# Start-up of the decoder's attention stage: first tokens and query weights loaded in pieces, low-part weight splits moved from GpSimd to the Vector engine

A Trainium2 kernel in raw Bass, reviewed for correctness before it was run.

## The reference

~~~python
import numpy as np
import jax
import jax.numpy as jnp
def _softmax(x, axis=-1):
    return jax.nn.softmax(x, axis=axis)
def _gelu(x):
    return jax.nn.gelu(x, approximate=True)
def _silu(x):
    return jax.nn.silu(x)
def _sigmoid(x):
    return jax.nn.sigmoid(x)
def _layernorm(x, axis=-1, eps=1e-05):
    m = jnp.mean(x, axis=axis, keepdims=True)
    v = jnp.var(x, axis=axis, keepdims=True)
    return (x - m) / jnp.sqrt(v + eps)
def _scatter_add(tgt, idx, src, axis=0):
    return tgt.at[idx].add(src)
def _segment_sum(src, seg, n):
    return jax.ops.segment_sum(src, seg, n)
kernel_name = 'mk_decoder_preln_d1_seqx_r4_d7a339'
def setup_inputs(seed: int=0):
    np.random.seed(seed)
    _w = jnp.asarray
    def _rec_inputs():
        import jax
        import jax.numpy as jnp
        _rk = jax.random.key(seed)
        x = 0.0003765 + 1 * jax.random.normal(jax.random.fold_in(_rk, 1), (8, 256, 512), jnp.float32)
        _lenS = 256 - jax.random.randint(jax.random.fold_in(_rk, 7), (8,), 0, max(1, 256 // 4) + 1, jnp.int32)
        _lenS2 = 256 - jax.random.randint(jax.random.fold_in(_rk, 8), (8,), 0, max(1, 256 // 4) + 1, jnp.int32)
        _ctx_2048P = jax.random.normal(jax.random.fold_in(_rk, 11), (8, 16, 512), jnp.float32)
        _ctx_2048c = jax.random.dirichlet(jax.random.fold_in(_rk, 511), 0.3 * jnp.ones((16,), jnp.float32), (8, 256))
        _ctx_2048t = jnp.einsum('bsk,bkd->bsd', _ctx_2048c, _ctx_2048P)
        _ctx_2048t = _ctx_2048t * jax.lax.rsqrt(jnp.mean(jnp.square(_ctx_2048t)) + 1e-12) * 0.953939
        ctx_2048 = -0.000292821 + 1.00034 * (_ctx_2048t + 0.3 * jax.random.normal(jax.random.fold_in(_rk, 611), (8, 256, 512), jnp.float32))
        return (x, ctx_2048)
    x, ctx_2048 = _rec_inputs()
    def _L0_attn_setup():
        import jax, jax.numpy as jnp
        import numpy as np
        HID = 512
        HEADS = 16
        HD = HID // HEADS
        EPS = 1e-06
        def _heads(x, b, s):
            return x.reshape(b, s, HEADS, HD).transpose(0, 2, 1, 3)
        key = jax.random.key(seed)
        ks = jax.random.split(key, 9)
        s = 1.0 / np.sqrt(HID)
        return {'hidden_states': jax.random.normal(ks[0], (4, 1024, HID), jnp.float32), 'q_w': jax.random.normal(ks[1], (HID, HID), jnp.float32) * s, 'q_b': jnp.zeros((HID,), jnp.float32), 'k_w': jax.random.normal(ks[2], (HID, HID), jnp.float32) * s, 'k_b': jnp.zeros((HID,), jnp.float32), 'v_w': jax.random.normal(ks[3], (HID, HID), jnp.float32) * s, 'v_b': jnp.zeros((HID,), jnp.float32), 'o_w': jax.random.normal(ks[4], (HID, HID), jnp.float32) * s, 'o_b': jnp.zeros((HID,), jnp.float32)}
    _L0_attn_all = _L0_attn_setup()
    _L0_attn_in = {k: v for k, v in _L0_attn_all.items() if k in ('q_w', 'q_b', 'k_w', 'k_b', 'v_w', 'v_b', 'o_w', 'o_b')}
    del _L0_attn_all
    def _L0_xattn_setup():
        import jax, jax.numpy as jnp
        import numpy as np
        key = jax.random.key(seed)
        k1, k2, k3, k4, k5 = jax.random.split(key, 5)
        B, D_MODEL, L = (2, 256, 512)
        HEAD_DIM = 8
        H = D_MODEL // HEAD_DIM
        return {'k': jax.random.normal(k1, (B, D_MODEL, L), dtype=jnp.float32), 'v': jax.random.normal(k2, (B, D_MODEL, L), dtype=jnp.float32), 'q': jax.random.normal(k3, (B, D_MODEL, L), dtype=jnp.float32), 'ssm_kernel': jax.random.normal(k4, (H, L), dtype=jnp.float32), 'D': jax.random.normal(k5, (H,), dtype=jnp.float32), 'head_dim': HEAD_DIM}
    _L0_xattn_all = _L0_xattn_setup()
    _L0_xattn_in = {k: v for k, v in _L0_xattn_all.items() if k in ('ssm_kernel', 'D')}
    del _L0_xattn_all
    def _L0_ffn_setup():
        import jax, jax.numpy as jnp
        import numpy as np
        NUM_EXPERTS = 16
        TOP_K = 4
        N_GROUP = 4
        TOPK_GROUP = 2
        SCALING = 2.5
        def _route(x, gate_weight, expert_bias):
            logits = x @ gate_weight.T
            scores = jax.nn.sigmoid(logits)
            biased = scores + expert_bias[None, :]
            T = x.shape[0]
            gsz = NUM_EXPERTS // N_GROUP
            grp = biased.reshape(T, N_GROUP, gsz)
            top2, _ = jax.lax.top_k(grp, 2)
            group_scores = top2.sum(-1)
            _, gidx = jax.lax.top_k(group_scores, TOPK_GROUP)
            gmask = jax.nn.one_hot(gidx, N_GROUP, dtype=scores.dtype).sum(1)
            emask = jnp.repeat(gmask, gsz, axis=1)
            masked = jnp.where(emask > 0, biased, -jnp.inf)
            _, sel = jax.lax.top_k(masked, TOP_K)
            w = jnp.take_along_axis(scores, sel, axis=1)
            w = w / (w.sum(-1, keepdims=True) + 1e-20)
            return (w * SCALING, sel)
        def _moe(x, w, sel, gate_proj, up_proj, down_proj):
            cw = (jax.nn.one_hot(sel, NUM_EXPERTS, dtype=x.dtype) * w[..., None]).sum(1)
            def body(acc, inp):
                g, u, d, we = inp
                y = jax.nn.silu(x @ g.T) * (x @ u.T) @ d.T
                return (acc + we[:, None] * y, None)
            out, _ = jax.lax.scan(body, jnp.zeros_like(x), (gate_proj, up_proj, down_proj, cw.T))
            return out
        key = jax.random.key(seed)
        ks = jax.random.split(key, 9)
        B, S, H, I = (2, 256, 512, 256)
        w = lambda k, shape: jax.random.normal(k, shape, jnp.float32) * 0.02
        return {'hidden_states': jax.random.normal(ks[0], (B, S, H), jnp.float32), 'gate_weight': w(ks[1], (NUM_EXPERTS, H)), 'expert_bias': jnp.zeros((NUM_EXPERTS,), jnp.float32), 'gate_proj': w(ks[2], (NUM_EXPERTS, I, H)), 'up_proj': w(ks[3], (NUM_EXPERTS, I, H)), 'down_proj': w(ks[4], (NUM_EXPERTS, H, I)), 'shared_gate': w(ks[5], (I, H)), 'shared_up': w(ks[6], (I, H)), 'shared_down': w(ks[7], (H, I))}
    _L0_ffn_all = _L0_ffn_setup()
    _L0_ffn_in = {k: v for k, v in _L0_ffn_all.items() if k in ('gate_weight', 'expert_bias', 'gate_proj', 'up_proj', 'down_proj', 'shared_gate', 'shared_up', 'shared_down')}
    del _L0_ffn_all
    return {'x': x, 'ctx_2048': ctx_2048, 'L0_attn_q_w': _L0_attn_in['q_w'], 'L0_attn_q_b': _L0_attn_in['q_b'], 'L0_attn_k_w': _L0_attn_in['k_w'], 'L0_attn_k_b': _L0_attn_in['k_b'], 'L0_attn_v_w': _L0_attn_in['v_w'], 'L0_attn_v_b': _L0_attn_in['v_b'], 'L0_attn_o_w': _L0_attn_in['o_w'], 'L0_attn_o_b': _L0_attn_in['o_b'], 'L0_xattn_ssm_kernel': _L0_xattn_in['ssm_kernel'], 'L0_xattn_D': _L0_xattn_in['D'], 'L0_ffn_gate_weight': _L0_ffn_in['gate_weight'], 'L0_ffn_expert_bias': _L0_ffn_in['expert_bias'], 'L0_ffn_gate_proj': _L0_ffn_in['gate_proj'], 'L0_ffn_up_proj': _L0_ffn_in['up_proj'], 'L0_ffn_down_proj': _L0_ffn_in['down_proj'], 'L0_ffn_shared_gate': _L0_ffn_in['shared_gate'], 'L0_ffn_shared_up': _L0_ffn_in['shared_up'], 'L0_ffn_shared_down': _L0_ffn_in['shared_down']}
def reference(x, ctx_2048, L0_attn_q_w, L0_attn_q_b, L0_attn_k_w, L0_attn_k_b, L0_attn_v_w, L0_attn_v_b, L0_attn_o_w, L0_attn_o_b, L0_xattn_ssm_kernel, L0_xattn_D, L0_ffn_gate_weight, L0_ffn_expert_bias, L0_ffn_gate_proj, L0_ffn_up_proj, L0_ffn_down_proj, L0_ffn_shared_gate, L0_ffn_shared_up, L0_ffn_shared_down):
    import jax
    import jax.numpy as jnp
    def _L0_attn_ref(hidden_states, q_w, q_b, k_w, k_b, v_w, v_b, o_w, o_b):
        import jax, jax.numpy as jnp
        import numpy as np
        HID = 512
        HEADS = 16
        HD = HID // HEADS
        EPS = 1e-06
        def _heads(x, b, s):
            return x.reshape(b, s, HEADS, HD).transpose(0, 2, 1, 3)
        b, s, _ = hidden_states.shape
        q = _heads(hidden_states @ q_w.T + q_b, b, s)
        k = _heads(hidden_states @ k_w.T + k_b, b, s)
        v = _heads(hidden_states @ v_w.T + v_b, b, s)
        qp = jax.nn.elu(q) + 1.0
        kp = jax.nn.elu(k) + 1.0
        kv = jnp.einsum('bhsd,bhse->bhde', kp, v)
        z = jnp.einsum('bhsd,bhd->bhs', qp, kp.sum(axis=2))[..., None]
        attn = jnp.einsum('bhsd,bhde->bhse', qp, kv) / (z + EPS)
        out = attn.transpose(0, 2, 1, 3).reshape(b, s, HID)
        return out @ o_w.T + o_b
    def _L0_xattn_ref(k, v, q, ssm_kernel, D, head_dim):
        import jax, jax.numpy as jnp
        import numpy as np
        B, HD, L = k.shape
        H = HD // head_dim
        fft_size = 2 * L
        k_ = k.reshape(B, H, head_dim, L)
        v_ = v.reshape(B, H, head_dim, L)
        q_ = q.reshape(B, H, head_dim, L)
        kv = jnp.einsum('bhil,bhjl->bijhl', k_, v_)
        kv_f = jnp.fft.rfft(kv, n=fft_size)
        kernel_f = jnp.fft.rfft(ssm_kernel, n=fft_size)
        y = jnp.fft.irfft(kv_f * kernel_f, n=fft_size)[..., :L]
        out = y + kv * D[None, None, None, :, None]
        out = jnp.einsum('bijhl,bhil->bjhl', out, q_)
        out = jnp.transpose(out, (0, 2, 1, 3)).reshape(B, H * head_dim, L)
        return out.astype(k.dtype)
    def _L0_ffn_ref(hidden_states, gate_weight, expert_bias, gate_proj, up_proj, down_proj, shared_gate, shared_up, shared_down):
        import jax, jax.numpy as jnp
        import numpy as np
        NUM_EXPERTS = 16
        TOP_K = 4
        N_GROUP = 4
        TOPK_GROUP = 2
        SCALING = 2.5
        def _route(x, gate_weight, expert_bias):
            logits = x @ gate_weight.T
            scores = jax.nn.sigmoid(logits)
            biased = scores + expert_bias[None, :]
            T = x.shape[0]
            gsz = NUM_EXPERTS // N_GROUP
            grp = biased.reshape(T, N_GROUP, gsz)
            top2, _ = jax.lax.top_k(grp, 2)
            group_scores = top2.sum(-1)
            _, gidx = jax.lax.top_k(group_scores, TOPK_GROUP)
            gmask = jax.nn.one_hot(gidx, N_GROUP, dtype=scores.dtype).sum(1)
            emask = jnp.repeat(gmask, gsz, axis=1)
            masked = jnp.where(emask > 0, biased, -jnp.inf)
            _, sel = jax.lax.top_k(masked, TOP_K)
            w = jnp.take_along_axis(scores, sel, axis=1)
            w = w / (w.sum(-1, keepdims=True) + 1e-20)
            return (w * SCALING, sel)
        def _moe(x, w, sel, gate_proj, up_proj, down_proj):
            cw = (jax.nn.one_hot(sel, NUM_EXPERTS, dtype=x.dtype) * w[..., None]).sum(1)
            def body(acc, inp):
                g, u, d, we = inp
                y = jax.nn.silu(x @ g.T) * (x @ u.T) @ d.T
                return (acc + we[:, None] * y, None)
            out, _ = jax.lax.scan(body, jnp.zeros_like(x), (gate_proj, up_proj, down_proj, cw.T))
            return out
        B, S, H = hidden_states.shape
        x = hidden_states.reshape(-1, H)
        w, sel = _route(x, gate_weight, expert_bias)
        out = _moe(x, w, sel, gate_proj, up_proj, down_proj)
        shared = jax.nn.silu(x @ shared_gate.T) * (x @ shared_up.T) @ shared_down.T
        return (out + shared).reshape(B, S, H)
    x = x + _L0_attn_ref(_layernorm(x, axis=-1), L0_attn_q_w, L0_attn_q_b, L0_attn_k_w, L0_attn_k_b, L0_attn_v_w, L0_attn_v_b, L0_attn_o_w, L0_attn_o_b)
    x = x + _L0_xattn_ref(ctx_2048, ctx_2048, _layernorm(x, axis=-1), L0_xattn_ssm_kernel, L0_xattn_D, 8)
    x = x + _L0_ffn_ref(_layernorm(x, axis=-1), L0_ffn_gate_weight, L0_ffn_expert_bias, L0_ffn_gate_proj, L0_ffn_up_proj, L0_ffn_down_proj, L0_ffn_shared_gate, L0_ffn_shared_up, L0_ffn_shared_down)
    return x
_drawn_inputs = setup_inputs
def setup_inputs(seed=0):
    import zlib
    import numpy as np
    out = dict(_drawn_inputs(seed))
    spreads = {'L0_attn_q_b': (0.0, 2.0),
     'L0_attn_k_b': (0.0, 2.0),
     'L0_attn_v_b': (0.0, 0.1),
     'L0_attn_o_b': (0.0, 0.1),
     'L0_ffn_expert_bias': (0.0, 0.8)}
    factors = {'L0_attn_q_w': 8.0,
     'L0_attn_k_w': 3.405,
     'L0_ffn_gate_weight': 8.0,
     'L0_ffn_gate_proj': 8.0,
     'L0_ffn_up_proj': 8.0,
     'L0_ffn_down_proj': 8.0,
     'L0_ffn_shared_gate': 8.0,
     'L0_ffn_shared_up': 8.0,
     'L0_ffn_shared_down': 8.0}
    for name, (base, spread) in spreads.items():
        noise = np.random.default_rng([zlib.crc32(name.encode()), seed]).standard_normal(out[name].shape)
        drawn = base * np.exp(spread * noise) if base else spread * noise
        out[name] = jnp.asarray(drawn.astype(out[name].dtype))
    for name, factor in factors.items():
        out[name] = (out[name] * factor).astype(out[name].dtype)
    return out
~~~

## The kernel before

This version passed the check below.

Parts that the change does not touch are left out, as marked.

~~~python
from contextlib import ExitStack
import numpy as np
import concourse.bass as bass
from concourse import mybir
F32 = mybir.dt.float32
F32R = mybir.dt.float32r
I32 = mybir.dt.int32
U32 = mybir.dt.uint32
ALU = mybir.AluOpType
ACT = mybir.ActivationFunctionType
AX_X = mybir.AxisListType.X
AX_XY = mybir.AxisListType.XY
P = 128
B, S, D = 8, 256, 512
NT = B * S // P
TPB = S // P
DC = D // P
HEADS, HD = 16, 32
CH, CD = 32, 8
NPAIR = CD * (CD + 1) // 2
GPD = P // HD
NE, I_FF = 16, 256
IC = I_FF // P
TOPK = 4
SLOT_T = 4
SLOT = SLOT_T * P
NSLOT = B * S * TOPK // SLOT + NE - 1
NFULL = B * S * TOPK // SLOT
NROW = NSLOT * SLOT
NCOL = NROW // P
LN_EPS = 1e-5
ATT_EPS = 1e-6
BIG = 3.0e38
KPAD = P - 1 + D
WRAP = 3
YROW = WRAP + CD
YGAP = 64
def decoder_program(nc, x, ctx2, qwT, kwT, vwT, owT, q_b, k_b, v_b, o_b, ssm, dskip, gateT, ebias,
                    gu_w, dn_w, c_ident, c_block, c_head, c_lt4, c_tri, c_free, c_slotk,
                    c_tok, out):
    with ExitStack() as ctx:
        def sb(name, shape, dt=F32):
            return ctx.enter_context(nc.sbuf_tensor(name, shape, dt))
        def sem(name):
            return ctx.enter_context(nc.semaphore(name))
        def sb_twice(name, shape):
            with nc.sbuf_tensor(f"{name}_rounded", shape, F32R) as rounded:
                pass
            return sb(name, shape), rounded
        kpad_d = nc.dram_tensor("kpad_d", (CH, KPAD + 1), F32).ap()
        xs_d = nc.dram_tensor("xs_d", (B * S + SLOT, D + NE), F32).ap()
        PS = ctx.enter_context(nc.psum_tensor("PS", [P, 8, 512], F32))
        X = sb("X", [P, NT, D])
# ... lines 54 to 57 left out
        LB = DC * B
# ... lines 59 to 65 left out
        QY, QYr = sb_twice("QY", [P, DC, B, S])
        wstage = QY[:].rearrange("p c b s -> p (c b s)").rearrange("p (w c n) -> p w c n", w=4, c=DC)
        st1 = ExitStack()
        def sb1(name, shape, dt=F32):
            return st1.enter_context(nc.sbuf_tensor(name, shape, dt))
        WH = sb1("WH", [P, 4, DC, D], F32R)
        WL = sb1("WL", [P, 4, DC, D], F32R)
# ... lines 73 to 92 left out
        KV = sb1("KV", [P, DC, P + GPD])
        dn = sb1("dn", [P, TPB * HEADS])
        rd = sb1("rd", [P, TPB * HEADS])
        at = sb1("at", [P, TPB, D])
        aTh = sb1("aTh", [P, DC, S], F32R)
        aTl = sb1("aTl", [P, DC, S], F32R)
        xo = xn[1]
        kpad = prod[0][:].rearrange("p c b n -> p (c b n)")[0:CH, 0:KPAD + 1]
        dsk = sb1("dsk", [CH, 1])
        ssm_in = sem("ssm_in")
        kpad_done, kpad_out = sem("kpad_done"), sem("kpad_out")
        tz_in = [sem(f"toeplitz_in{k}") for k in range(2)]
        c2_in = [sem(f"context_in{k}") for k in range(2)]
        consts_in = sem("consts_in")
        x_in = [sem(f"x_in{i}") for i in range(3)]
        w_in = [sem(f"w_in{i}") for i in range(4)]
        memsets = sem("memsets")
        w_hi = sem("w_hi")
        w_lo = sem("w_lo")
        ko_lo = sem("ko_lo")
        bn = [sem(f"ln{i}_bn") for i in range(2)]
        mvs = [sem(f"ln{i}_mv") for i in range(2)]
        ves = [sem(f"ln{i}_ve") for i in range(2)]
        rss = [sem(f"ln{i}_rstd") for i in range(2)]
        xns = [sem(f"ln{i}_xn") for i in range(2)]
        trs = [sem(f"ln{i}_transposed") for i in range(2)]
        xT_hi, xT_lo = sem("xT_hi"), sem("xT_lo")
        nqb_done, km_done = sem("nqb_done"), sem("km_done")
        q_ps, q_neg, q_act, qp_done = sem("q_ps"), sem("q_neg"), sem("q_act"), sem("qp_done")
        k_ps, kt_done, k_act, kp_done = sem("k_ps"), sem("kt_done"), sem("k_act"), sem("kp_done")
        v_ps, v_done = sem("v_ps"), sem("v_done")
        kv_ps, kv_done = sem("kv_ps"), sem("kv_done")
        att_ps, dn_done, rd_done, at_done = sem("att_ps"), sem("dn_done"), sem("rd_done"), sem("at_done")
        aT_ps, aT_hi, aT_lo = sem("aT_ps"), sem("aT_hi"), sem("aT_lo")
# ... lines 127 to 160 left out
            pe.wait_ge(y_read[k], 2 * i)
            for c in chunks:
                for m in range(c + 1):
                    mm = pe.matmul(PS[:, DC * k + c].rearrange("p (b n) -> p b n", n=YGAP)[:, :, 0:NPAIR],
                                   Tz[k][:, (c - m) * P:(c - m + 1) * P], prod[k][:, m], start=(m == 0), stop=(m == c))
                mm.then_inc(conv_ps[k], 1)
        @block_.sync
        def _(sp):
            def load_x(a, b, i):
                sp.dma_start(X[:, TPB * a:TPB * b], x[a:b].rearrange("b (t p) n -> p (b t) n", p=P)).then_inc(x_in[i], 16)
            def load_w(i, w):
                sp.dma_start(wstage[:, i], w.rearrange("(c p) n -> p c n", p=P)).then_inc(w_in[i], 16)
            load_x(0, 1, 0)
            sp.dma_start(ident[:], c_ident).then_inc(x_in[0], 16)
            load_w(0, qwT)
            load_w(1, kwT)
            sp.dma_start(qb[:], q_b).then_inc(consts_in, 16)
            sp.dma_start(kb[:], bcast_rows(k_b)).then_inc(consts_in, 16)
            sp.dma_start(vb[:], bcast_rows(v_b)).then_inc(consts_in, 16)
            sp.dma_start(ob[:], bcast_rows(o_b)).then_inc(consts_in, 16)
            sp.dma_start(block[:], c_block).then_inc(consts_in, 16)
            sp.dma_start(headm[:], c_head).then_inc(consts_in, 16)
            load_w(2, vwT)
            load_x(1, 2, 1)
            load_w(3, owT)
            load_x(2, B, 2)
            sp.wait_ge(memsets, 1)
            sp.dma_start(kpad[:, P - 1:KPAD], ssm).then_inc(ssm_in, 16)
# ... lines 189 to 210 left out
        def rstd_last(pool, t):
            wait_apart(pool, mvs[1], TPB * (B - 1) + t + 1)
            nc.gpsimd.tensor_scalar(ve[1][:, t:t + 1], mv[1][:, t:t + 1, 1], LN_EPS, None, ALU.add).then_inc(ves[1], 1)
            pool.wait_ge(ves[1], B + t)
            nc.gpsimd.tensor_tensor(rs[1][:, t:t + 1], ve[1][:, t:t + 1], nhalf[:, 0:1], ALU.pow).then_inc(rss[1], 1)
        @block_.gpsimd
        def _(pool):
            nc.gpsimd.memset(kpad[:], 0.0).then_inc(memsets, 1)
            nc.gpsimd.memset(nhalf[:], -0.5).then_inc(memsets, 1)
            nc.gpsimd.memset(v1[:, :, :, P:P + 1], 1.0).then_inc(memsets, 1)
            pool.wait_ge(memsets, 3)
            rstd(pool, 0, 0)
            pool.wait_ge(w_hi, 2)
            nc.gpsimd.tensor_tensor(WL[:, 1], wstage[:, 1], WH[:, 1].bitcast(F32), ALU.subtract).then_inc(ko_lo, 1)
            rstd(pool, 0, 1)
            pool.wait_ge(w_hi, 4)
            nc.gpsimd.tensor_tensor(WL[:, 3], wstage[:, 3], WH[:, 3].bitcast(F32), ALU.subtract).then_inc(ko_lo, 1)
            pool.wait_ge(ssm_in, 32)
            nc.gpsimd.tensor_tensor(kpad[:, P - 1:P], kpad[:, P - 1:P], dsk[:], ALU.add).then_inc(kpad_done, 1)
            wait_apart(pool, kpad_out, 16)
            products(pool, 0, 0)
            with pool.Fori(1, B - 1) as b:
                rstd(pool, 0, b + 1)
                rstd(pool, 1, b - 1)
            pool.wait_ge(qp_done, B)
            products(pool, 0, 1)
            rstd(pool, 1, B - 2)
            products(pool, 1, 0)
            for t in range(TPB):
                rstd_last(pool, t)
        @block_.scalar
        def _(act):
            def split_hi(i):
                act.wait_ge(w_in[i], 16)
                act.activation(WH[:, i], wstage[:, i], ACT.Copy).then_inc(w_hi, 1)
            def x_hi(b):
                for t in range(TPB):
                    act.wait_ge(trs[0], TPB * b + t + 1)
                    act.activation(xTh[:, :, t * P:(t + 1) * P], PS[:, 6 + t].rearrange("p (c n) -> p c n", c=DC),
                                   ACT.Copy).then_inc(xT_hi, 1)
            def q_evac(b):
                for c in range(DC):
# ... lines 253 to 262 left out
            def a_hi(b):
                for t in range(TPB):
                    act.wait_ge(aT_ps, TPB * b + t + 1)
                    act.activation(aTh[:, :, t * P:(t + 1) * P], PS[:, 6 + t].rearrange("p (c n) -> p c n", c=DC),
                                   ACT.Copy).then_inc(aT_hi, 1)
            def qy_evac(b, banks=(6, 7), tiles=range(TPB)):
                for t in tiles:
                    wait_apart(act, trs[1], TPB * b + t + 1)
                    act.activation(QY[:, :, b, t * P:(t + 1) * P], PS[:, banks[t]].rearrange("p (c n) -> p c n", c=DC),
                                   ACT.Copy).then_inc(qy_done, 1)
            def step(b, first=False, last=False):
                q_evac(b)
                if not (isinstance(b, int) and b < 2):
                    qy_evac(b - 2)
                k_evac(b)
                if not first:
                    a_hi(b - 1)
                if not last:
                    x_hi(b + 1)
            split_hi(0)
            x_hi(0)
            for i in range(1, 4):
                split_hi(i)
            act.wait_ge(nqb_done, 1)
            step(0, first=True)
            step(1)
            with act.Fori(2, B - 1) as b:
                step(b)
            step(B - 1, last=True)
            a_hi(B - 1)
            qy_evac(B - 2, banks=(4, 5))
            qy_evac(B - 1, tiles=(0,))
        @block_.vector
        def _(dve):
            def ln_stats(ln, b):
                for t in range(TPB):
                    if ln == 0:
                        i = b if isinstance(b, int) and b < 2 else 2
                        wait_apart(dve, x_in[i], 32 if i == 0 else 16)
                    else:
                        wait_apart(dve, x1_done, TPB * b + t + 1)
                    dve.bn_stats(stt[ln][:, t], X[:, TPB * b + t]).then_inc(bn[ln], 1)
                    wait_apart(dve, bn[ln], TPB * b + t + 1)
                    dve.bn_aggr(mv[ln][:, t], stt[ln][:, t]).then_inc(mvs[ln], 1)
            def ln_norm(ln, b):
                dve.wait_ge(rss[ln], b + 1)
                dve.wait_ge(trs[ln], TPB * b)
                for t in range(TPB):
                    dve.tensor_scalar(xn[ln][:, t], X[:, TPB * b + t], mv[ln][:, t, 0:1], rs[ln][:, t:t + 1],
                                      ALU.subtract, ALU.mult).then_inc(xns[ln], 1)
            def x_lo(b):
                for t in range(TPB):
                    dve.wait_ge(xT_hi, TPB * b + t + 1)
                    dve.tensor_tensor(xTl[:, :, t * P:(t + 1) * P], PS[:, 6 + t].rearrange("p (c n) -> p c n", c=DC),
                                      xTh[:, :, t * P:(t + 1) * P].bitcast(F32), ALU.subtract).then_inc(xT_lo, 1)
            def qp(b):
                dve.wait_ge(q_act, (DC + 1) * (b + 1))
# ... lines 320 to 337 left out
            def kv_mask(b):
                dve.wait_ge(kv_ps, b + 1)
                for h in range(2):
                    ps = PS[:, 4 + h, 0:2 * (P + 1)].rearrange("p (c n) -> p c n", c=2)
                    dve.tensor_tensor(KV[:, 2 * h:2 * h + 2, 0:P], ps[:, :, 0:P],
                                      block[:].unsqueeze(1).broadcast_to([P, 2, P]), ALU.mult).then_inc(kv_done, 1)
                    dve.tensor_tensor(KV[:, 2 * h:2 * h + 2, P:], ps[:, :, P:P + 1].broadcast_to([P, 2, GPD]),
                                      headm[:].unsqueeze(1).broadcast_to([P, 2, GPD]), ALU.mult).then_inc(kv_done, 1)
            def att_norm(b):
                dve.wait_ge(att_ps, TPB * (b + 1))
# ... lines 348 to 360 left out
            def a_lo(b):
                for t in range(TPB):
                    dve.wait_ge(aT_hi, TPB * b + t + 1)
                    dve.tensor_tensor(aTl[:, :, t * P:(t + 1) * P], PS[:, 6 + t].rearrange("p (c n) -> p c n", c=DC),
                                      aTh[:, :, t * P:(t + 1) * P].bitcast(F32), ALU.subtract).then_inc(aT_lo, 1)
            def x_add(b):
                for t in range(TPB):
# ... lines 368 to 383 left out
                k_phi(b)
                v_bias(b)
                if not first:
                    x_add(b - 1)
                kv_mask(b)
                if not last:
                    x_lo(b + 1)
                if not first:
                    ln_stats(1, b - 1)
                    if last:
                        att_norm(b)
                    ln_norm(1, b - 1)
            ln_stats(0, 0)
            ln_norm(0, 0)
            def w_lo_part(i):
                dve.wait_ge(w_hi, i + 1)
                dve.tensor_tensor(WL[:, i], wstage[:, i], WH[:, i].bitcast(F32), ALU.subtract).then_inc(w_lo, 1)
            w_lo_part(0)
            x_lo(0)
            dve.wait_ge(consts_in, 16 * 6)
            dve.tensor_scalar(nqb[:], qb[:], -1.0, None, ALU.mult).then_inc(nqb_done, 1)
            w_lo_part(2)
            dve.wait_ge(memsets, 3)
            step(0, first=True)
            step(1)
            with dve.Fori(2, B - 1) as b:
                step(b)
            step(B - 1, last=True)
            a_lo(B - 1)
            for t in range(TPB):
                dve.tensor_tensor(X[:, TPB * (B - 1) + t], X[:, TPB * (B - 1) + t], ob[:], ALU.add).then_inc(xo_done, 1)
            for t in range(TPB):
                i = TPB * (B - 1) + t
                dve.wait_ge(xo_done, i + 1)
                dve.wait_ge(o_ps, i + 1)
# ... lines 419 to 425 left out
                dve.tensor_scalar(xn[1][:, t], X[:, i], mv[1][:, t, 0:1], rs[1][:, t:t + 1],
                                  ALU.subtract, ALU.mult).then_inc(xns[1], 1)
        @block_.tensor
        def _(pe):
            def transpose_tiles(src, banks, done, tiles=range(TPB)):
                for t in tiles:
                    for c in range(DC):
                        last = pe.transpose(PS[:, banks + t, c * P:(c + 1) * P], src[:, t, c * P:(c + 1) * P], ident[:])
                    last.then_inc(done, 1)
            def t1(b):
                pe.wait_ge(xns[0], TPB * (b + 1))
                if not (isinstance(b, int) and b <= 1):
                    pe.wait_ge(xo_done, TPB * (b - 1))
                transpose_tiles(xn[0], 6, trs[0])
            def qproj(b):
                pe.wait_ge(xT_hi, TPB * (b + 1))
                pe.wait_ge(xT_lo, TPB * (b + 1))
                pe.wait_ge(kv_done, 4 * b)
                for c in range(DC):
                    o = PS[:, 4 + c // 2, (c % 2) * S:(c % 2 + 1) * S]
                    for hc in range(DC):
                        w = (0, hc, slice(c * P, (c + 1) * P))
                        mm = three_pass(pe, o, WH[(slice(None),) + w], WL[(slice(None),) + w], xTh[:, hc], xTl[:, hc],
                                        hc == 0, hc == DC - 1)
                    mm.then_inc(q_ps, 1)
            def token_proj(i, srch, srcl, bank, done):
                for t in range(TPB):
                    for c in range(DC):
                        ts = slice(t * P, (t + 1) * P)
                        mm = three_pass(pe, PS[:, bank + t], srch[:, c, ts], srcl[:, c, ts], WH[:, i, c], WL[:, i, c],
                                        c == 0, c == DC - 1)
                    mm.then_inc(done, 1)
            def att_t(b, last=False):
                pe.wait_ge(at_done, 2 * TPB * (b + 1))
                if last:
                    pe.wait_ge(qy_done, TPB * (b - 1))
                    pe.wait_ge(xo_done, TPB * b)
                else:
                    pe.wait_ge(qy_done, TPB * b)
                transpose_tiles(at, 6, aT_ps)
# ... lines 466 to 478 left out
            def att(b):
                pe.wait_ge(kv_done, 4 * (b + 1))
                pe.wait_ge(qp_done, b + 1)
                for t in range(TPB):
                    for c in range(DC):
                        o = PS[:, 2 * t + c // 2, (c % 2) * (P + GPD):(c % 2 + 1) * (P + GPD)]
                        mm = pe.matmul(o, qpT[:, c, t * P:(t + 1) * P], KV[:, c], start=True, stop=True)
                    mm.then_inc(att_ps, 1)
            def t2(b):
                pe.wait_ge(xns[1], TPB * (b + 1))
                pe.wait_ge(xo_done, TPB * (b + 1))
                pe.wait_ge(xT_lo, TPB * (b + 3) if not isinstance(b, int) else TPB * min(b + 3, B))
                transpose_tiles(xn[1], 6, trs[1])
            def step(b, first=False, last=False):
                qproj(b)
                if not (isinstance(b, int) and b < 2):
                    t2(b - 2)
                pe.wait_ge(ko_lo, 1)
                pe.wait_ge(at_done, 2 * TPB * b)
                token_proj(1, xTh, xTl, 0, k_ps)
                if not first:
                    att_t(b - 1)
                pe.wait_ge(w_lo, 2)
                token_proj(2, xTh, xTl, 2, v_ps)
                if not first:
                    pe.wait_ge(ko_lo, 2)
                    oproj(b - 1)
                kv(b)
                if not last:
                    t1(b + 1)
                att(b)
            pe.wait_ge(x_in[0], 32)
            t1(0)
            pe.wait_ge(w_hi, 1)
            pe.wait_ge(w_lo, 1)
            step(0, first=True)
            step(1)
            with pe.Fori(2, B - 1) as b:
                step(b)
            step(B - 1, last=True)
            att_t(B - 1, last=True)
            convolve(pe, 0, 0)
            pe.wait_ge(xns[1], TPB * (B - 1))
            pe.wait_ge(kv_done, 4 * B)
            transpose_tiles(xn[1], 4, trs[1])
            oproj(B - 1)
            pe.wait_ge(qy_done, TPB * (B - 1))
# ... lines 526 to 549 left out
        def sb2(name, shape, dt=F32):
            return st2.enter_context(nc.sbuf_tensor(name, shape, dt))
        Q2 = [sb2(f"Q2{k}", [P, LB, 2 * CD]) for k in range(2)]
        Y = [sb2(f"Y{k}", [P, LB, 3, YROW]) for k in range(2)]
# ... lines 554 to 558 left out
        if True:
            @block_.sync
            def _(sp):
# ... lines 562 to 578 left out
                for t in range(SLOT_T):
                    rows = slice(B * S + t * P, B * S + (t + 1) * P)
                    sp.dma_start(xs_d[rows], zrow[:]).then_inc(zero_out, 16)
                    next_heads(3 + t)
# ... lines 583 to 587 left out
            def _(pool):
# ... lines 589 to 595 left out
                def shared_lo(a, b):
                    nc.gpsimd.tensor_tensor(wl[:, a:b], ws[:, a:b], wh[:, a:b].bitcast(F32), ALU.subtract
                                            ).then_inc(fixed_lo, 1)
                pool.wait_ge(fixed_hi, 3)
                nc.gpsimd.tensor_tensor(gw_hl[:, :, 1], gw[:], gw_hl[:, :, 0].bitcast(F32), ALU.subtract).then_inc(fixed_lo, 1)
                products(pool, CH // 2 - 1, 1)
                shared_lo(0, 3)
                shared_lo(3, DC + IC)
            @block_.scalar
            def _(act):
                def pair_of_heads(i):
                    for k in range(2):
                        if isinstance(i, int) and i == 0 and k == 1:
                            wait_apart(act, trs[1], TPB * B)
                            act.activation(QY[:, :, B - 1, P:], PS[:, 7].rearrange("p (c n) -> p c n", c=DC),
                                           ACT.Copy).then_inc(qy_done, 1)
                        if isinstance(i, int) and i == 0:
                            wait_apart(act, qy_done, TPB * (B - 1) + k + 1)
                        else:
                            wait_apart(act, term_behind, 2 * i + k - 1)
                        act.activation(Q2[k][:].rearrange("p a (t j) -> p a t j", t=2),
                                       QYh[:, :, bass.ds((2 * i + k) * CD, CD)].unsqueeze(2).broadcast_to([P, LB, 2, CD]),
                                       ACT.Copy).then_inc(q2_done, 1)
                        act.wait_ge(conv_ps[k], DC * (i + 1))
                        rows = y_psum(k)[:, :, CD:4 * CD].rearrange("p a (s j) -> p a s j", s=3)
                        act.activation(Y[k][:, :, :, WRAP:], rows, ACT.Copy).then_inc(y_rows[k], 1)
                        act.activation(Y[k][:, :, :, 0:WRAP], rows[:, :, :, CD - WRAP:], ACT.Copy).then_inc(y_rows[k], 1)
                for i in range(4):
                    pair_of_heads(i)
                act.wait_ge(gw_in, 16)
                act.activation(gw_hl[:, :, 0], gw[:], ACT.Copy).then_inc(fixed_hi, 1)
                act.wait_ge(shared_in, 32)
                act.activation(wh[:, 0:DC], ws[:, 0:DC], ACT.Copy).then_inc(fixed_hi, 1)
                pair_of_heads(4)
                act.activation(wh[:, DC:], ws[:, DC:], ACT.Copy).then_inc(fixed_hi, 1)
                with act.Fori(5, CH // 2) as i:
                    pair_of_heads(i)
            @block_.vector
            def _(dve):
                def shifted_by(ap, offset, dims):
                    return bass.AP(tensor=ap.tensor, offset=ap.offset + offset, ap=[ap.ap[0], ap.ap[1]] + dims)
                def terms_ahead(i, k):
                    dve.wait_ge(q2_done, 2 * i + k + 1)
                    dve.wait_ge(y_rows[k], 2 * (i + 1))
                    if not (isinstance(i, int) and i == 0):
                        wait_apart(dve, reduced, 2 * i + k - 1)
                    y, q = y_psum(k), Q2[k][:]
# ... lines 643 to 676 left out
        NG = NT // SLOT_T
        NX = 3
# ... lines 679 to 713 left out
        LG = sb("LG", [P, NT, NE])
        SC = sb("SC", [P, NT, NE])
        BI = sb("BI", [P, NT, NE])
        MB = sb("MB", [P, NT, NE])
# ... lines 718 to 722 left out
        EF = sb("EF", [P, NT, TOPK])
        OH = qER[:, 1].rearrange("p c s -> p (c s)").rearrange("p (t r e) -> p t r e", t=NT, r=TOPK)
        OT = xn3_all[:, 0:2].rearrange("p k n -> p (k n)").rearrange("p (t r e) -> p t r e", t=NT, r=TOPK)
        SEL = sb("SEL", [P, NT, NE])
        SM = sb("SM", [P, NT, NE])
        WE = sb("WE", [P, NT, NE])
        dsum, drec = sb("dsum", [P, NT]), sb("drec", [P, NT])
        TOT = sb("TOT", [P, NT, NE])
        acc = [qER[:, 0, 2 * k].rearrange("p (t e) -> p t e", t=NT) for k in range(2)]
        NSK = sb("NSK", [P, NE, B * S // SLOT])
        NS = sb("NS", [P, NE])
        se = [sb(f"se{k}", [P, NE]) for k in range(2)]
        base = sb("base", [P, NE])
        POS = sb("POS", [P, NT, NE])
        DEST = sb("DEST", [P, NT, TOPK])
        DI, LOWI, HII = (sb(n, [P, NT, TOPK], I32) for n in ("DI", "LOWI", "HII"))
        LOW, HIF, TOKV = (sb(n, [P, NT, TOPK]) for n in ("LOW", "HIF", "TOKV"))
        LAST = sb("LAST", [P, 1], I32)
        SLE = xn3[2][:, 0:NSLOT * NE].rearrange("p (s e) -> p s e", e=NE)
        ESF = sb("ESF", [P, NSLOT])
        IDX = sb("IDX", [P, NCOL], U32)
        WPOS = sb("WPOS", [P, NCOL])
        ES = sb("ES", [P, NSLOT], I32)
        MORE = sb("MORE", [P, 1], I32)
        HOT = 2
# ... lines 748 to 765 left out
        NPART = IC + 1
# ... lines 767 to 771 left out
        def half(n):
            return slice(n * SLOT // 2, (n + 1) * SLOT // 2)
        def tile_columns(i):
            return slice((i % SLOT_T) * P, (i % SLOT_T + 1) * P)
        def expert_part(w, part):
            return gu_part(w, part) if part < IC else w[:, DC:].rearrange("p c n -> p (c n)")
        def expert_of(eng, slot):
            return eng.value_load(ES[0:1, bass.ds(slot, 1)], min_val=0, max_val=NE - 1)
# ... lines 780 to 794 left out
        if True:
# ... lines 796 to 845 left out
            def _(pool):
# ... lines 847 to 857 left out
                def hid_lo(g, c):
                    wait_apart(pool, h_hi5, IC * g + c + 1)
                    nc.gpsimd.tensor_tensor(hTl5[:, c], hh5[c][:], hTh5[:, c].bitcast(F32), ALU.subtract).then_inc(h_lo5, 1)
                def gathers(s, first=False):
                    if not first:
# ... lines 863 to 927 left out
            def _(act):
# ... lines 929 to 935 left out
                def x3_hi(i):
                    act.wait_ge(t4_ps, i + 1)
                    act.activation(xT(i // SLOT_T, 0)[:, :, tile_columns(i)], bank_chunks(6 + i % 2), ACT.Copy).then_inc(xT_hi, 1)
                def silu(n, c, part=0, tokens=slice(0, SLOT)):
                    act.wait_ge(gu_ps5, IC * n + c + part + 1)
                    act.activation(sg5[c][:, tokens], PS[:, 0 if part else 2 * c, tokens], ACT.Silu).then_inc(silu5, 1)
                def up(g, c):
                    if g > 0:
                        wait_apart(act, h_lo5, IC * (g - 1) + c + 1)
                    act.activation(hh5[c][:], PS[:, 2 * c + 1], ACT.Copy).then_inc(up5, 1)
                def hid_hi(n, c, part=0, tokens=slice(0, SLOT)):
                    act.wait_ge(hh_done5, IC * n + c + part + 1)
                    act.activation(hTh5[:, c, tokens], hh5[c][:, tokens], ACT.Copy).then_inc(h_hi5, 1)
                def y_shared_out(g, t):
                    act.wait_ge(y_ps5, SLOT_T * g + t + 1)
                    act.activation(y_shared(g)[:, t], PS[:, 6 + t % 2], ACT.Copy).then_inc(yo_done, 1)
                def w_hi(s, part):
                    wait_apart(act, w_in5[part], 16 * (s + 1))
                    act.activation(expert_part(wh, part), expert_part(ws, part), ACT.Copy).then_inc(w_hi5, 1)
                def x_hi(s, d):
                    act.wait_ge(xT_ps5, DC * s + d + 1)
                    act.activation(xTh5[:, d], PS[:, 4 + d % 2], ACT.Copy).then_inc(xT_hi5, 1)
                def y_out(s, t, first=False, dst=yo):
                    if not first:
# ... lines 960 to 1021 left out
            def _(pe):
# ... lines 1023 to 1038 left out
                def router(i):
# ... lines 1040 to 1045 left out
                    mm.then_inc(rt_ps, 1)
                def gate_up5(n, c, d, xh, xl, tokens=slice(0, SLOT), banks=None):
                    for m in range(2):
                        col = slice(m * P, (m + 1) * P)
# ... lines 1050 to 1100 left out
                def body(s, final=False):
                    for d in range(DC):
                        slot_gate_up(s, 0, d)
                    if not (isinstance(s, int) and s == 0):
                        pe.wait_ge(w_lo5, NPART * s)
                    for t in range(SLOT_T):
                        down5(s - 1 + NG, t)
                    if final:
                        pe.wait_ge(w_lo5, NPART * s + 2)
                        pe.wait_ge(hh_done5, IC * (s + NG))
                        for n in range(2):
                            if n == 1:
                                pe.wait_ge(hh_done5, IC * (s + NG) + 1)
                            for d in range(DC):
                                gate_up5(s + NG, 1, d, xTh5, xTl5, half(n), banks=(2, 0)[n])
                    else:
                        for d in range(DC):
                            slot_gate_up(s, 1, d)
# ... lines 1119 to 1161 left out
            def _(dve):
# ... lines 1163 to 1171 left out
                def x3_lo(i):
                    dve.wait_ge(xT_hi, i + 1)
                    dve.tensor_tensor(xT(i // SLOT_T, 1)[:, :, tile_columns(i)], bank_chunks(6 + i % 2),
                                      xT(i // SLOT_T, 0)[:, :, tile_columns(i)].bitcast(F32), ALU.subtract).then_inc(xT_lo, 1)
                for i in range(NT):
                    x2(i)
# ... lines 1178 to 1253 left out
                reduce(NS[:], NSK[:])
                tt_post(POS[:], cur[:], TOT[:], ALU.subtract)
                cur, k, n = NS, 1, 0
                while k < NE:
# ... lines 1258 to 1261 left out
                ends = cur
                tt(base[:], ends[:], NS[:], ALU.subtract)
                link(dve.tensor_scalar(base[:], base[:], float(SLOT), None, ALU.mult))
                tt(POS[:], POS[:], base[:].unsqueeze(1).broadcast_to([P, NT, NE]), ALU.add)
# ... lines 1266 to 1272 left out
                link(dve.tensor_copy(LOW[:], LOWI[:]))
                tt_post(TOKV[:], tok[:, 0:NT].unsqueeze(2).broadcast_to([P, NT, TOPK]), LOW[:], ALU.subtract)
                link(dve.tensor_scalar(LOWI[:], DI[:], P - 1, None, ALU.bitwise_and))
                link(dve.tensor_copy(LOW[:], LOWI[:]))
# ... lines 1277 to 1296 left out
                dve.tensor_tensor(IDX[:].rearrange("p (s t) -> p s t", t=SLOT_T), PS[:, 5, 0:NCOL].rearrange("p (s t) -> p s t", t=SLOT_T),
                                  tok[:, NT:].unsqueeze(1).broadcast_to([P, NSLOT, SLOT_T]), ALU.add).then_inc(idx_ready, 1)
                def w_lo(s, part):
                    dve.wait_ge(w_hi5, NPART * s + part + 1)
                    dve.tensor_tensor(expert_part(wl, part), expert_part(ws, part), expert_part(wh, part).bitcast(F32),
                                      ALU.subtract).then_inc(w_lo5, 1)
                def x_lo(s, d):
                    dve.wait_ge(xT_hi5, DC * s + d + 1)
                    dve.tensor_tensor(xTl5[:, d], PS[:, 4 + d % 2], xTh5[:, d].bitcast(F32), ALU.subtract).then_inc(xT_lo5, 1)
                def hidden(s, c, part=0, tokens=slice(0, SLOT)):
                    wait_apart(dve, h_lo5, IC * (s + NG) + c - 1)
                    dve.wait_ge(silu5, IC * (s + NG) + c + part + 1)
                    dve.tensor_tensor(hh5[c][:, tokens], PS[:, 1 if part else 2 * c + 1, tokens], sg5[c][:, tokens], ALU.mult
                                      ).then_inc(hh_done5, 1)
                def hid_lo(s, c, part=0, tokens=slice(0, SLOT)):
                    dve.wait_ge(h_hi5, IC * (s + NG) + c + part + 1)
                    dve.tensor_tensor(hTl5[:, c, tokens], hh5[c][:, tokens], hTh5[:, c, tokens].bitcast(F32), ALU.subtract
                                      ).then_inc(h_lo5, 1)
                def add_shared(g):
# ... lines 1316 to 1318 left out
                def body(s, final=False, added=None):
                    hidden(s - 1, 1)
                    hid_lo(s - 1, 1)
                    if added is not None:
                        add_shared(added)
                    w_lo(s, 1)
                    hidden(s, 0)
                    hid_lo(s, 0)
                    w_lo(s, 2)
                    if not final:
                        w_lo(s + 1, 0)
                        for d in range(DC):
                            x_lo(s + 1, d)
                add_shared(0)
                add_shared(1)
                w_lo(0, 0)
                add_shared(2)
                for d in range(DC):
# ... lines 1337 to 1339 left out
                last = more + (NFULL - 1)
                w_lo(0, 1)
                hidden(0, 0)
                hid_lo(0, 0)
                w_lo(0, 2)
                w_lo(1, 0)
                for d in range(DC):
                    x_lo(1, d)
# ... lines 1348 to 1354 left out
_NAMES = ["x", "ctx2", "qwT", "kwT", "vwT", "owT", "q_b", "k_b", "v_b", "o_b", "ssm", "dskip", "gateT", "ebias",
          "gu_w", "dn_w", "c_ident", "c_block", "c_head", "c_lt4", "c_tri", "c_free", "c_slotk",
          "c_tok"]
def lay_out(x, ctx_2048, L0_attn_q_w, L0_attn_q_b, L0_attn_k_w, L0_attn_k_b, L0_attn_v_w, L0_attn_v_b,
            L0_attn_o_w, L0_attn_o_b, L0_xattn_ssm_kernel, L0_xattn_D, L0_ffn_gate_weight, L0_ffn_expert_bias,
            L0_ffn_gate_proj, L0_ffn_up_proj, L0_ffn_down_proj, L0_ffn_shared_gate, L0_ffn_shared_up,
            L0_ffn_shared_down):
    f = np.ascontiguousarray
    c = np.asarray(ctx_2048).reshape(B, CH, CD, DC, P)[..., ::-1].transpose(1, 4, 3, 0, 2)
    c = np.concatenate([c, c], axis=-1)
    g = np.concatenate([np.asarray(L0_ffn_gate_proj), np.asarray(L0_ffn_shared_gate)[None]])
    u = np.concatenate([np.asarray(L0_ffn_up_proj), np.asarray(L0_ffn_shared_up)[None]])
    d = np.concatenate([np.asarray(L0_ffn_down_proj), np.asarray(L0_ffn_shared_down)[None]])
    gu = np.stack([g, u], axis=1).reshape(NE + 1, 2, IC, P, DC, P).transpose(0, 5, 2, 4, 1, 3)
    gu = gu.reshape(NE + 1, P, IC, DC * 2 * P)
    dn = d.transpose(0, 2, 1).reshape(NE + 1, IC, P, D).transpose(0, 2, 1, 3)
    p = np.arange(P)
    e = np.arange(NE)
    vals = [
        f(x), f(c), f(np.asarray(L0_attn_q_w).T), f(np.asarray(L0_attn_k_w).T), f(np.asarray(L0_attn_v_w).T),
        f(np.asarray(L0_attn_o_w).T), f(np.asarray(L0_attn_q_b).reshape(DC, P).T), f(L0_attn_k_b), f(L0_attn_v_b), f(L0_attn_o_b),
        f(L0_xattn_ssm_kernel), f(np.asarray(L0_xattn_D)[:, None]), f(np.asarray(L0_ffn_gate_weight).T),
        f(L0_ffn_expert_bias), f(gu), f(dn),
        np.eye(P, dtype=np.float32),
        (p[:, None] // HD == p[None, :] // HD).astype(np.float32),
        (p[:, None] // HD == np.arange(GPD)).astype(np.float32),
        np.broadcast_to((np.arange(4)[None, :] < np.arange(4)[:, None]).astype(np.float32), (P, 4, 4)).copy(),
        (p[:, None] < p[None, :]).astype(np.float32),
        np.broadcast_to(p.astype(np.float32), (P, P)).copy(),
        np.broadcast_to(np.arange(B * S // SLOT, dtype=np.float32) * SLOT, (P, B * S // SLOT)).copy(),
        np.concatenate([np.arange(NT)[None, :] * P + p[:, None] - B * S,
                        B * S + np.arange(SLOT_T)[None, :] * P + p[:, None]], axis=1).astype(np.float32),
    ]
    return dict(zip(_NAMES, vals))
def kernel(**inputs):
# ... lines 1390 to 1394 left out
    for name, a in lay_out(**inputs).items():
        arrays[f"in_{name}"] = a
        args.append(nc.dram_tensor(f"in_{name}", a.shape, _mybir.dt.from_np(a.dtype), kind="ExternalInput").ap())
    out = nc.dram_tensor("out_y", (B * S + SLOT, D), F32, kind="ExternalOutput").ap()
    decoder_program(nc, *args, out)
    r = _run(nc, [arrays], core_ids=[0])
    return r.results[0]["out_y"][:B * S].reshape(B, S, D)
~~~

## The change

The change shortens the time before the first query projection. The first batch's two token tiles arrive on separate DMAs so layer-norm statistics can begin after the first. The query weight is re-laid on the host into four output-column blocks, and each block is loaded and split into high and low parts as it arrives. The low parts of the key and output weights move from GpSimd to the Vector engine, so `w_lo` alone counts the key, value and output splits.

~~~diff
--- before.py
+++ after.py
@@ -104,13 +104,14 @@
         tz_in = [sem(f"toeplitz_in{k}") for k in range(2)]
         c2_in = [sem(f"context_in{k}") for k in range(2)]
         consts_in = sem("consts_in")
         x_in = [sem(f"x_in{i}") for i in range(3)]
+        x_first = sem("x_first")
         w_in = [sem(f"w_in{i}") for i in range(4)]
+        wq_hi, wq_lo = sem("wq_hi"), sem("wq_lo")
         memsets = sem("memsets")
         w_hi = sem("w_hi")
         w_lo = sem("w_lo")
-        ko_lo = sem("ko_lo")
         bn = [sem(f"ln{i}_bn") for i in range(2)]
         mvs = [sem(f"ln{i}_mv") for i in range(2)]
         ves = [sem(f"ln{i}_ve") for i in range(2)]
         rss = [sem(f"ln{i}_rstd") for i in range(2)]
@@ -169,11 +170,15 @@
             def load_x(a, b, i):
                 sp.dma_start(X[:, TPB * a:TPB * b], x[a:b].rearrange("b (t p) n -> p (b t) n", p=P)).then_inc(x_in[i], 16)
             def load_w(i, w):
                 sp.dma_start(wstage[:, i], w.rearrange("(c p) n -> p c n", p=P)).then_inc(w_in[i], 16)
-            load_x(0, 1, 0)
+            sp.dma_start(X[:, 0], x[0, 0:P]).then_inc(x_first, 16)
+            sp.dma_start(X[:, 1], x[0, P:2 * P]).then_inc(x_in[0], 16)
             sp.dma_start(ident[:], c_ident).then_inc(x_in[0], 16)
-            load_w(0, qwT)
+            for c in range(DC):
+                sp.dma_start(wstage[:, 0, :, c * P:(c + 1) * P], qwT[c]).then_inc(w_in[0], 16)
+            sp.wait_ge(x_in[0], 32)
+            sp.wait_ge(w_in[0], 32)
             load_w(1, kwT)
             sp.dma_start(qb[:], q_b).then_inc(consts_in, 16)
             sp.dma_start(kb[:], bcast_rows(k_b)).then_inc(consts_in, 16)
             sp.dma_start(vb[:], bcast_rows(v_b)).then_inc(consts_in, 16)
@@ -219,13 +224,9 @@
             nc.gpsimd.memset(nhalf[:], -0.5).then_inc(memsets, 1)
             nc.gpsimd.memset(v1[:, :, :, P:P + 1], 1.0).then_inc(memsets, 1)
             pool.wait_ge(memsets, 3)
             rstd(pool, 0, 0)
-            pool.wait_ge(w_hi, 2)
-            nc.gpsimd.tensor_tensor(WL[:, 1], wstage[:, 1], WH[:, 1].bitcast(F32), ALU.subtract).then_inc(ko_lo, 1)
             rstd(pool, 0, 1)
-            pool.wait_ge(w_hi, 4)
-            nc.gpsimd.tensor_tensor(WL[:, 3], wstage[:, 3], WH[:, 3].bitcast(F32), ALU.subtract).then_inc(ko_lo, 1)
             pool.wait_ge(ssm_in, 32)
             nc.gpsimd.tensor_tensor(kpad[:, P - 1:P], kpad[:, P - 1:P], dsk[:], ALU.add).then_inc(kpad_done, 1)
             wait_apart(pool, kpad_out, 16)
             products(pool, 0, 0)
@@ -278,9 +279,12 @@
                 if not first:
                     a_hi(b - 1)
                 if not last:
                     x_hi(b + 1)
-            split_hi(0)
+            for c in range(DC):
+                cols = slice(c * P, (c + 1) * P)
+                act.wait_ge(w_in[0], 16 * (c + 1))
+                act.activation(WH[:, 0, :, cols], wstage[:, 0, :, cols], ACT.Copy).then_inc(wq_hi, 1)
             x_hi(0)
             for i in range(1, 4):
                 split_hi(i)
             act.wait_ge(nqb_done, 1)
@@ -297,9 +301,12 @@
             def ln_stats(ln, b):
                 for t in range(TPB):
                     if ln == 0:
                         i = b if isinstance(b, int) and b < 2 else 2
-                        wait_apart(dve, x_in[i], 32 if i == 0 else 16)
+                        if i == 0 and t == 0:
+                            wait_apart(dve, x_first, 16)
+                        else:
+                            wait_apart(dve, x_in[i], 32 if i == 0 else 16)
                     else:
                         wait_apart(dve, x1_done, TPB * b + t + 1)
                     dve.bn_stats(stt[ln][:, t], X[:, TPB * b + t]).then_inc(bn[ln], 1)
                     wait_apart(dve, bn[ln], TPB * b + t + 1)
@@ -392,18 +399,26 @@
                     ln_stats(1, b - 1)
                     if last:
                         att_norm(b)
                     ln_norm(1, b - 1)
+            def wq_lo_part(c):
+                cols = slice(c * P, (c + 1) * P)
+                dve.wait_ge(wq_hi, c + 1)
+                dve.tensor_tensor(WL[:, 0, :, cols], wstage[:, 0, :, cols], WH[:, 0, :, cols].bitcast(F32), ALU.subtract
+                                  ).then_inc(wq_lo, 1)
+            def w_lo_part(i):
+                dve.wait_ge(w_hi, i)
+                dve.tensor_tensor(WL[:, i], wstage[:, i], WH[:, i].bitcast(F32), ALU.subtract).then_inc(w_lo, 1)
             ln_stats(0, 0)
             ln_norm(0, 0)
-            def w_lo_part(i):
-                dve.wait_ge(w_hi, i + 1)
-                dve.tensor_tensor(WL[:, i], wstage[:, i], WH[:, i].bitcast(F32), ALU.subtract).then_inc(w_lo, 1)
-            w_lo_part(0)
+            for c in range(DC):
+                wq_lo_part(c)
             x_lo(0)
+            w_lo_part(1)
             dve.wait_ge(consts_in, 16 * 6)
             dve.tensor_scalar(nqb[:], qb[:], -1.0, None, ALU.mult).then_inc(nqb_done, 1)
             w_lo_part(2)
+            w_lo_part(3)
             dve.wait_ge(memsets, 3)
             step(0, first=True)
             step(1)
             with dve.Fori(2, B - 1) as b:
@@ -439,10 +454,13 @@
                 transpose_tiles(xn[0], 6, trs[0])
             def qproj(b):
                 pe.wait_ge(xT_hi, TPB * (b + 1))
                 pe.wait_ge(xT_lo, TPB * (b + 1))
-                pe.wait_ge(kv_done, 4 * b)
+                if not (isinstance(b, int) and b == 0):
+                    pe.wait_ge(kv_done, 4 * b)
                 for c in range(DC):
+                    if isinstance(b, int) and b == 0:
+                        pe.wait_ge(wq_lo, c + 1)
                     o = PS[:, 4 + c // 2, (c % 2) * S:(c % 2 + 1) * S]
                     for hc in range(DC):
                         w = (0, hc, slice(c * P, (c + 1) * P))
                         mm = three_pass(pe, o, WH[(slice(None),) + w], WL[(slice(None),) + w], xTh[:, hc], xTl[:, hc],
@@ -492,26 +510,24 @@
             def step(b, first=False, last=False):
                 qproj(b)
                 if not (isinstance(b, int) and b < 2):
                     t2(b - 2)
-                pe.wait_ge(ko_lo, 1)
+                pe.wait_ge(w_lo, 1)
                 pe.wait_ge(at_done, 2 * TPB * b)
                 token_proj(1, xTh, xTl, 0, k_ps)
                 if not first:
                     att_t(b - 1)
                 pe.wait_ge(w_lo, 2)
                 token_proj(2, xTh, xTl, 2, v_ps)
                 if not first:
-                    pe.wait_ge(ko_lo, 2)
+                    pe.wait_ge(w_lo, 3)
                     oproj(b - 1)
                 kv(b)
                 if not last:
                     t1(b + 1)
                 att(b)
             pe.wait_ge(x_in[0], 32)
             t1(0)
-            pe.wait_ge(w_hi, 1)
-            pe.wait_ge(w_lo, 1)
             step(0, first=True)
             step(1)
             with pe.Fori(2, B - 1) as b:
                 step(b)
@@ -1370,9 +1386,9 @@
     dn = d.transpose(0, 2, 1).reshape(NE + 1, IC, P, D).transpose(0, 2, 1, 3)
     p = np.arange(P)
     e = np.arange(NE)
     vals = [
-        f(x), f(c), f(np.asarray(L0_attn_q_w).T), f(np.asarray(L0_attn_k_w).T), f(np.asarray(L0_attn_v_w).T),
+        f(x), f(c), f(np.asarray(L0_attn_q_w).T.reshape(DC, P, DC, P).transpose(2, 1, 0, 3)), f(np.asarray(L0_attn_k_w).T), f(np.asarray(L0_attn_v_w).T),
         f(np.asarray(L0_attn_o_w).T), f(np.asarray(L0_attn_q_b).reshape(DC, P).T), f(L0_attn_k_b), f(L0_attn_v_b), f(L0_attn_o_b),
         f(L0_xattn_ssm_kernel), f(np.asarray(L0_xattn_D)[:, None]), f(np.asarray(L0_ffn_gate_weight).T),
         f(L0_ffn_expert_bias), f(gu), f(dn),
         np.eye(P, dtype=np.float32),
~~~

## The check

The check is the build for the chip, then a run in the instruction-level simulator with its race detector on. The run must end, and the outputs must be finite and agree with the reference within bounds. The ways it can end:

A. it passes
B. a data race: two accesses to the same memory (SBUF, PSUM or DRAM) that nothing orders, a PSUM bank conflict among them
C. a semaphore race: a wait that different increments can meet, or an increment or clear that is not ordered with a wait and can change what the wait sees
D. deadlock or hang: instructions wait on each other for ever, whether the build finds the cycle, the simulator stops, or the run times out
E. NaN or inf turns up in an output or on the way
F. wrong values: finite, but they differ from the reference by more than the check allows
G. a read of memory that was never written or still holds another tile's data, or an access out of bounds
H. the build refuses the kernel: no space, an operand or instruction that the hardware rules do not allow, or a check of the builder such as low-precision accumulation
I. the chip stops the program with an error

## The review, before the run

**Query weight arrival (least trust).** SP issues four DMAs back to back, `sp.dma_start(wstage[:, 0, :, c * P:(c + 1) * P], qwT[c]).then_inc(w_in[0], 16)`, with no wait between them. ScalarE then does `act.wait_ge(w_in[0], 16 * (c + 1))` before reading block c. So thresholds 16, 32 and 48 are partial counts on one semaphore with four increments in flight.

Value 16 can come from block 0, 1, 2 or 3. With completions in the order 1, 0, 2, 3, ScalarE would read `wstage[:, 0, :, 0:128]` while block 0 is still landing. Only the wait for 64 names a unique set. The new `sp.wait_ge(w_in[0], 32)` is also partial: any two of the four meet it. It stands after all four issues, so it does not serialise them.

The Trainium skill, "DMA: Bandwidth & Descriptors", says completion is not FIFO per issuing engine and asks for one semaphore per in-flight slot. Sharing the SP queue therefore closes nothing.

The visible older code keeps away from this pattern. `w_in`, `x_in`, `tz_in` and `c2_in` are lists, while `consts_in` and `ssm_in` are waited on at their full totals, 96 and 32. The change itself gives tile 0 its own `x_first`. A detector that checks which increments can satisfy a wait should object here. One that credits the wait to a single DMA could call it a data race on `wstage`. One that treats a queue as ordered would let it pass.

**First tokens.** `x_first` has one increment, and DVE waits for 16 before `X[:, 0]`. `x_in[0]` gets `X[:, 1]` and `ident`, 32 in all. DVE, PE and SP all wait for 32. Safe.

**Layout.** `q_w.T.reshape(DC, P, DC, P).transpose(2, 1, 0, 3)` gives (c, p, hc, n). `qwT[c]` therefore fills `wstage[p, 0, hc, c*128+n]`, the same contents as before. Shapes match at [128, 4, 128].

**`wq_hi` and `wq_lo`.** ScalarE makes four increments in order, and DVE waits for c+1. DVE makes four, and PE waits for c+1 in `qproj(0)`. PE's view of `WH` follows through DVE. Later trips need no wait.

**`w_hi` and `w_lo`.** `split_hi` now runs for i = 1..3, so `w_hi` ends at 3, and `w_lo_part(i)` waits for i. `w_lo` reaches 1, 2, 3 for k, v, o, and PE waits for 1, 2, 3 before those projections. The shown `ko_lo` uses are gone.

**Reuse of `wstage` as `QY`.** The first `qy_evac` is in step 2, behind `trs[1]` from `t2(0)`. PE reached that after `wait_ge(w_lo, 3)` in step 1. DVE's last `wstage` read precedes it. Safe.

**Deadlock.** DVE needs `wq_hi` up to 4, then `xT_hi`, then `w_hi` 1. ScalarE supplies these in exactly that order. ScalarE waits on `nqb_done` only after all splits, and DVE issues `nqb` after part 1 and before waiting for parts 2 and 3. SP's two new waits need only DMAs already issued. The two GpSimd waits removed cannot block anything. No cycle.

**PSUM.** `qproj(0)` keeps banks 4 and 5, and the dropped wait was `kv_done >= 0`. Bank order is unchanged.

**Numerics and build rules.** It is the same high/low subtraction, on DVE instead of GpSimd, over whole-partition operands into F32R tiles. No new dtype, no extra SBUF and only two more semaphores net. Nothing is read unwritten if the DMAs land in order.

Chances: A 13%, B 9%, C 71%, D 2%, E 1%, F 1%, G 1%, H 2%, I 0%.

Forecast: C

## The result

The version failed with a semaphore race.

~~~text
SemaphoreRace: Activation (I-166) waits for semaphore $120 w_in0 >= 16, which can be met by SP (I-55) (incremented it to 16) and also by SP (I-58) (incremented it to 64): on hardware the wait may pass after either.
~~~

## The repair

A later version passed the same check. Against the failing version:

~~~diff
--- before.py
+++ after.py
@@ -100,19 +100,20 @@
         kpad = prod[0][:].rearrange("p c b n -> p (c b n)")[0:CH, 0:KPAD + 1]
         dsk = sb1("dsk", [CH, 1])
         ssm_in = sem("ssm_in")
         kpad_done, kpad_out = sem("kpad_done"), sem("kpad_out")
         tz_in = [sem(f"toeplitz_in{k}") for k in range(2)]
         c2_in = [sem(f"context_in{k}") for k in range(2)]
         consts_in = sem("consts_in")
         x_in = [sem(f"x_in{i}") for i in range(3)]
         x_first = sem("x_first")
-        w_in = [sem(f"w_in{i}") for i in range(4)]
+        w_in = [None] + [sem(f"w_in{i}") for i in range(1, 4)]
+        wq_in = [sem(f"wq_in{c}") for c in range(DC)]
         wq_hi, wq_lo = sem("wq_hi"), sem("wq_lo")
         memsets = sem("memsets")
         w_hi = sem("w_hi")
         w_lo = sem("w_lo")
         bn = [sem(f"ln{i}_bn") for i in range(2)]
         mvs = [sem(f"ln{i}_mv") for i in range(2)]
         ves = [sem(f"ln{i}_ve") for i in range(2)]
         rss = [sem(f"ln{i}_rstd") for i in range(2)]
         xns = [sem(f"ln{i}_xn") for i in range(2)]
@@ -169,21 +170,21 @@
         def _(sp):
             def load_x(a, b, i):
                 sp.dma_start(X[:, TPB * a:TPB * b], x[a:b].rearrange("b (t p) n -> p (b t) n", p=P)).then_inc(x_in[i], 16)
             def load_w(i, w):
                 sp.dma_start(wstage[:, i], w.rearrange("(c p) n -> p c n", p=P)).then_inc(w_in[i], 16)
             sp.dma_start(X[:, 0], x[0, 0:P]).then_inc(x_first, 16)
             sp.dma_start(X[:, 1], x[0, P:2 * P]).then_inc(x_in[0], 16)
             sp.dma_start(ident[:], c_ident).then_inc(x_in[0], 16)
             for c in range(DC):
-                sp.dma_start(wstage[:, 0, :, c * P:(c + 1) * P], qwT[c]).then_inc(w_in[0], 16)
+                sp.dma_start(wstage[:, 0, :, c * P:(c + 1) * P], qwT[c]).then_inc(wq_in[c], 16)
             sp.wait_ge(x_in[0], 32)
-            sp.wait_ge(w_in[0], 32)
+            sp.wait_ge(wq_in[1], 16)
             load_w(1, kwT)
             sp.dma_start(qb[:], q_b).then_inc(consts_in, 16)
             sp.dma_start(kb[:], bcast_rows(k_b)).then_inc(consts_in, 16)
             sp.dma_start(vb[:], bcast_rows(v_b)).then_inc(consts_in, 16)
             sp.dma_start(ob[:], bcast_rows(o_b)).then_inc(consts_in, 16)
             sp.dma_start(block[:], c_block).then_inc(consts_in, 16)
             sp.dma_start(headm[:], c_head).then_inc(consts_in, 16)
             load_w(2, vwT)
             load_x(1, 2, 1)
@@ -276,19 +277,19 @@
                 if not (isinstance(b, int) and b < 2):
                     qy_evac(b - 2)
                 k_evac(b)
                 if not first:
                     a_hi(b - 1)
                 if not last:
                     x_hi(b + 1)
             for c in range(DC):
                 cols = slice(c * P, (c + 1) * P)
-                act.wait_ge(w_in[0], 16 * (c + 1))
+                act.wait_ge(wq_in[c], 16)
                 act.activation(WH[:, 0, :, cols], wstage[:, 0, :, cols], ACT.Copy).then_inc(wq_hi, 1)
             x_hi(0)
             for i in range(1, 4):
                 split_hi(i)
             act.wait_ge(nqb_done, 1)
             step(0, first=True)
             step(1)
             with act.Fori(2, B - 1) as b:
                 step(b)
~~~

## Why

**The fault.** SP issues four loads of the query weight with nothing between them, all on one semaphore: `sp.dma_start(wstage[:, 0, :, c * P:(c + 1) * P], qwT[c]).then_inc(w_in[0], 16)` for c = 0 to 3. ScalarE waits for them one at a time with `act.wait_ge(w_in[0], 16 * (c + 1))`, that is 16, 32, 48 and 64, and reads block c after each wait.

The total is 4 × 16 = 64, so only the wait for 64 fixes which loads have finished. A count of 16 says only that 16 increments have arrived. Nothing orders the four completions, so those increments need not be block 0's.

**The message.** It concerns the first of these waits, `w_in0 >= 16` on Activation. It names two SP instructions that can meet it: I-55, which took the semaphore to 16, and I-58, which took it to 64. The values 16 and 64 fit the first and last of the four increments, so I-55 to I-58 are very probably the four block loads; the message does not print their source lines.

I-55 raised the count to 16 first, so the simulated order may well have been the one the author counted on. The checker refuses the wait because another order would also satisfy it. It objected to the wait itself and did not report an overlapping access to `wstage`.

By the same arithmetic the waits for 32 and 48 are ambiguous, and so is SP's new `sp.wait_ge(w_in[0], 32)`. The tool names only the first case. SP's wait sits after all four issues, so it could not have serialised them.

**The repair.** `wq_in = [sem(f"wq_in{c}") for c in range(DC)]` gives each block its own semaphore. Each load increments `wq_in[c]` and ScalarE waits with `act.wait_ge(wq_in[c], 16)`. One DMA adds 16 and the wait asks for all 16, so it can be met only when that block has landed. This cures the fault: the read of block c is now ordered after the write of block c.

`sp.wait_ge(wq_in[1], 16)` replaces SP's partial wait, which would have been ambiguous too. It now means that block 1 has landed. That is enough, because the next load shown, `load_w(1, kwT)`, writes `wstage[:, 1]` and needs no query block; the wait only delays it.

`w_in = [None] + [sem(f"w_in{i}") for i in range(1, 4)]` drops the unused shared semaphore and keeps indices 1 to 3 for `load_w` and `split_hi`. The repair has no unrelated lines.

The split token load, the new weight layout and the `w_lo` counts stayed as they were, and the repaired version passed with them.

**Not settled.** The run stopped at this message, so it does not show whether the waits for 32 and 48, or SP's, would each have been reported in turn.

## On a chip

Yes, it could do harm: ScalarE could split a query block whose bytes are still landing, putting stale data into `WH`, from which wrong values could reach the query projection. This rests on the Trainium skill, "DMA: Bandwidth & Descriptors", which says completions are not first-in first-out per issuing engine and reports stale reads on trn2 when two in-flight DMAs shared one semaphore; this kernel was not run on a chip.

## The review in hindsight

The review was right and placed its least trust on the right line. The deciding step was to set the thresholds 16, 32 and 48 against four increments in flight on `w_in[0]` and to note that "Only the wait for 64 names a unique set". It also saw that `sp.wait_ge(w_in[0], 32)` comes after all four issues and so orders none of them. Comparing with `consts_in` and `ssm_in`, which are waited on at their full totals, made the departure visible.

One statement is too narrow: "Value 16 can come from block 0, 1, 2 or 3" treats each load's 16 as arriving together. Each load's outermost dimension is 128 partitions, so by the rule on the DMA page it runs on 16 engines that count separately. On a chip the first 16 could therefore be a mixture from several blocks, with none of them complete. The forecast does not change.

## What to carry to other kernels

When one load is cut into pieces so that work can start earlier, count the increments in flight on its semaphore: a wait below their total does not say which piece has landed. Give each piece its own semaphore, or wait for the full total. A shared issuing queue does not order completions, as the Trainium skill's "DMA: Bandwidth & Descriptors" states. A simulated run whose loads finish in the expected order does not make a partial wait sound.
